# A change to a kernel

A Trainium2 kernel in raw Bass. Each change is traced through the code before it is run; then its result is given, and at the end why.

## The inputs

The reference program's inputs, by name, type and shape:

~~~text
L0_attn_x: float32 [4, 512, 256]
L0_attn_Wq_down: float32 [256, 48]
L0_attn_q_norm_w: float32 [48]
L0_attn_Wq_up: float32 [48, 2048]
L0_attn_Wq_rope: float32 [256, 1024]
L0_attn_Wkv_down: float32 [256, 64]
L0_attn_kv_norm_w: float32 [64]
L0_attn_Wk_up: float32 [64, 2048]
L0_attn_Wv_up: float32 [64, 2048]
L0_attn_Wk_rope: float32 [256, 1024]
L0_attn_Wout: float32 [2048, 256]
L0_ffn_gate_w: float32 [16, 256]
L0_ffn_W1: float32 [16, 176, 256]
L0_ffn_W2: float32 [16, 256, 176]
L0_ffn_W3: float32 [16, 176, 256]
L0_ffn_Ws1: float32 [352, 256]
L0_ffn_Ws2: float32 [256, 352]
L0_ffn_Ws3: float32 [352, 256]
L0_c: float32 [4, 256]
L0_wmod: float32 [256, 1536]
~~~

## The kernel

This version passes the check below. Parts that the changes do not touch are left out, as marked.

~~~python
from contextlib import ExitStack
import math
import numpy as np
import concourse.bass as bass
from concourse import mybir
F32 = mybir.dt.float32
F32R = mybir.dt.float32r
F16 = mybir.dt.float16
I32 = mybir.dt.int32
U32 = mybir.dt.uint32
ALU = mybir.AluOpType
ACT = mybir.ActivationFunctionType
AX_X = mybir.AxisListType.X
P = 128
NB, SEQ, D = 4, 512, 256
TB = SEQ // P
NT = NB * TB
KD = D // P
H, HD, RD = 16, 128, 64
QL, KL = 48, 64
# ... lines 21 to 24 left out
E, TOPK, EG, TOPG = 16, 4, 4, 2
# ... lines 26 to 34 left out
CYCLE = 4
# ... lines 36 to 42 left out
UNITS = H * TB
PAIRS = H // 2
AHEAD = 3
MAX_AHEAD = 2 * TB
SPARE = P - RD - QL
LATENTS = KL + QL
# ... lines 49 to 70 stand in the diff
assert AUX_N % 2 == 0
ASIDE = 1
LOGIT_ORDER = [b for b in range(NB) if b != ASIDE] + [ASIDE]
PADS = SLOT_TILES // NB
assert PADS * NB == SLOT_TILES
def program(nc, x, cT, wmod, wdn, wqup, wkup, wvup, wout, wrope, trig, eye, qnw_bc, kvw, kvw2, wgate, w13, w2,
            route, out):
    ctx = ExitStack()
    with ctx:
        def sb(name, shape, dt=F32):
            return ctx.enter_context(nc.sbuf_tensor(name, shape, dt))
        def sem(name):
            return ctx.enter_context(nc.semaphore(name))
# ... lines 84 to 101 left out
        def sb2(name, shape, dt=F32):
            return attention.enter_context(nc.sbuf_tensor(name, shape, dt))
# ... lines 104 to 116 left out
        lat_st = sb2("lat_st", [P, 2, 2, SEQ], F32R)
# ... lines 118 to 120 left out
        qk = sb2("qk", [P, RING, 2, 2, SEQ], F32R)
# ... lines 122 to 135 left out
        h_hl = sb1("h_hl", [P, 2, KD, SEQ], F32R)
# ... lines 137 to 150 left out
        h_f = sb1("h_f", [P, KD, SEQ])
        gabs, gsgn = h_f[:, 0, :], h_f[:, 1, :]
        wvup_s = sb1("wvup_s", [P, H, KL])
        kvw2_s = sb1("kvw2_s", [P, 1])
        xn = halves[:, 1, 0:2 * TB * D].rearrange("p (a t d) -> p a t d", a=2, t=TB)
        dsq = mod_o[:].rearrange("p a w n -> p (a w n)")[:, 0:2 * TB * (QL + KL)].rearrange("p (t n) -> p t n", t=2 * TB)
        def h_slot(b):
            return h_st if b == 0 else h_hl
        def ab_used(ab):
            return ab[0:KL].rearrange("p (h c) -> p h c", h=H)[:, :, 0:QL]
        def lat_slot(b):
# ... lines 162 to 169 stand in the diff
        p_hi = sb2("p_hi", [P, TB, SEQ], F16)
        p_lo = sb2("p_lo", [P, TB, SEQ], F16)
        oT = sb2("oT", [P, 2, 2, SEQ], F32R)
        y_gate = sb2("y_gate", [P, 2, 2, D])
# ... lines 174 to 234 left out
        ld_a, ld_b, ld_c, ld_d, ld_m, ld_v = (sem(n) for n in ("ld_a", "ld_b", "ld_c", "ld_d", "ld_m", "ld_v"))
        ld_x = [sem(f"ld_x{b}") for b in range(NB)]
        dve_c, pool_c = sem("dve_c"), sem("pool_c")
        c_exp, c_sil, mod_mm, mod_ev = sem("c_exp"), sem("c_sil"), sem("mod_mm"), sem("mod_ev")
        ab_mm, ab_ev = sem("ab_mm"), sem("ab_ev")
        m_mm, m_ev, g_mm, g_ev = sem("m_mm"), sem("m_ev"), sem("g_mm"), sem("g_ev")
        wr_h, wr_l, ab_h, ab_l = sem("wr_h"), sem("wr_l"), sem("ab_h"), sem("ab_l")
        zeroed = sem("zeroed")
        p_stat, p_rstd, p_xn, p_tr, p_h, p_hhi, p_hlo = (sem(n) for n in
            ("p_stat", "p_rstd", "p_xn", "p_tr", "p_h", "p_hhi", "p_hlo"))
        p_dn, p_ssq, p_rms, p_ncq, p_ctr, p_chi, p_clo, p_st, p_cst = (sem(n) for n in
            ("p_dn", "p_ssq", "p_rms", "p_ncq", "p_ctr", "p_chi", "p_clo", "p_st", "p_cst"))
        p_dnev = sem("p_dnev")
        staged_h, staged_l, p_st0 = sem("staged_h"), sem("staged_l"), sem("p_st0")
        filled = [sem("filled0"), sem("filled1")]
        s_score, s_max, s_exp, s_mm, s_sh, s_pv, s_norm, s_rinv = (sem(n) for n in
            ("s_score", "s_max", "s_exp", "s_mm", "s_sh", "s_pv", "s_norm", "s_rinv"))
        s_pl, v_h, v_l, log_set = (sem(n) for n in ("s_pl", "v_h", "v_l", "log_set"))
# ... lines 253 to 260 stand in the diff
        padded, pad_set, sent, masked, counted, listed, indexed, extended = (sem(n) for n in
            ("padded", "pad_set", "sent", "masked", "counted", "listed", "indexed", "extended"))
        z_x, z_hi, z_lo, z_h, z_sl, z_g, z_gt, z_gTc, z_y, z_zg = (sem(n) for n in
            ("z_x", "z_hi", "z_lo", "z_h", "z_sl", "z_g", "z_gt", "z_gTc", "z_y", "z_zg"))
        e_go, f_centred, f_h2p = sem("e_go"), sem("f_centred"), sem("f_h2p")
        z_now = sem("z_now")
        e_mul, e_sel, e_idx, e_yc = (sem(n) for n in ("e_mul", "e_sel", "e_idx", "e_yc"))
        ld_s = [sem(f"ld_s{j}") for j in range(CYCLE)]
        e_put = [sem(f"e_put{j}") for j in range(CYCLE)]
        ld_y = [sem(f"ld_y{j}") for j in range(PARTS_AHEAD)]
        y_half, y_sum, y_gat, y_add = sem("y_half"), sem("y_sum"), sem("y_gat"), sem("y_add")
        mb_st = [sem("mb_st0"), sem("mb_st1")]
        mb_ld = [sem("mb_ld0"), sem("mb_ld1")]
        ld_ws, ld_ws2, ld_w = sem("ld_ws"), sem("ld_ws2"), sem("ld_w")
        w_h, w_l, f_stat, f_rstd, f_h2, f_tr, f_h2T, f_lg, f_sg = (sem(n) for n in
            ("w_h", "w_l", "f_stat", "f_rstd", "f_h2", "f_tr", "f_h2T", "f_lg", "f_sg"))
        e_x, e_hi, e_lo, e_h, e_sl, e_g, e_gt, e_gTc, e_y = (sem(n) for n in
            ("e_x", "e_hi", "e_lo", "e_h", "e_sl", "e_g", "e_gt", "e_gTc", "e_y"))
        block = ctx.enter_context(nc.Block())
        def aux_count(i, k):
            return k + 1 if i is None else AUX_N * i + len(AUX_FIRST) + k + 1
        def aux_home(i, k):
            return aux_bank[(k if i is None else len(AUX_FIRST) + k) % 2]
        def read_out(i, t):
            if t[0] == "sh":
                return s_sh, head_count(i, t[1]) + 1
# ... lines 287 to 293 stand in the diff
        def head_count(i, s):
            return s if i is None else H * i + s
        def pair_count(i, r):
# ... lines 297 to 302 stand in the diff
            k = 0
            for u in range(UNITS):
                for t in AUX_AT[u]:
                    yield u, k, t
                    k += 1
        AUX_K = {t: k for u, k, t in aux_tasks()}
        def prep_batch(i, r):
            return i if r < PAIRS else (i + 1) % NB
# ... lines 311 to 322 left out
        def expert_steps(engine, step, look_up=None):
# ... lines 324 to 345 left out
        def _(sp):
# ... lines 347 to 349 left out
            for b in range(NB):
                sp.dma_start(xa[:, TB * (b + 1):TB * (b + 2), :],
                             x[SEQ * b:SEQ * (b + 1)].rearrange("(t p) d -> p t d", p=P)).then_inc(ld_x[b], 16)
# ... lines 353 to 359 left out
            def store_inputs(b):
                sp.wait_ge(p_hhi, b + 1)
                sp.wait_ge(p_hlo, b + 1)
                sp.dma_start(h_dram[b], h_slot(b)[:].bitcast(F32).rearrange("p a k t -> p (a k t)"))\
                    .then_inc(p_st0 if b == 0 else p_st, 16)
# ... lines 365 to 373 left out
            def stage_inputs(b):
                sp.dma_start(h_st[:].bitcast(F32).rearrange("p a k t -> p (a k t)"),
                             h_dram[bass.ds(b, 1)].rearrange("b p n -> (b p) n")).then_inc(staged_h, 16)
            def stage_latents(b, par):
# ... lines 378 to 403 stand in the diff
                sp.dma_start(lat_dram[b], lat_slot(b).bitcast(F32).rearrange("p a t -> p (a t)"))\
                    .then_inc(p_st0 if b == 0 else p_cst, 16)
# ... lines 406 to 409 left out
            store_latents(0)
            for b in range(2):
# ... lines 412 to 421 stand in the diff
            for q in mb_st:
# ... lines 423 to 444 stand in the diff
                    sp.wait_ge(*modulated(b - 2))
                sp.dma_start(modb[:, b % 2].rearrange("p a n -> p (a n)"), mod_dram[b]).then_inc(mb_ld[b % 2], 16)
                if b == 0:
# ... lines 448 to 485 left out
        def _(pe):
# ... lines 487 to 546 left out
            def aux(i, k, t):
                dst = aux_home(i, k)
                if i is None and k >= 2:
                    pe.wait_ge(*read_out(None, AUX_FIRST[k - 2]))
                elif i is not None and k >= 2:
                    pe.wait_ge(*read_out(i, (LAST if isinstance(i, int) else AUX_LIST)[k - 2]))
                elif i is not None:
                    kind, s = AUX_LIST[AUX_N - 2 + k]
                    pe.wait_ge(*read_out(i, (kind, s - (H if kind == "sh" else PAIRS))))
                if t[0] == "pr":
# ... lines 557 to 560 left out
                    of = slice(w * P, (w + 1) * P)
# ... lines 562 to 564 left out
                elif t[0] == "kl":
                    r = t[1]
                    if i is not None and r == PAIRS:
                        pe.wait_ge(staged_l, 16 * (i + 1))
                    g = r % PAIRS
                    par = 0 if i is None else prep_batch(i, r) % 2
# ... lines 571 to 573 left out
                elif t[0] == "sh":
                    s = t[1]
                    pe.wait_ge(s_max, (0 if i is None else UNITS * i) + TB * (s + 1))
                    for q in range(TB):
                        at = (TB * s + q) % MAXES
                        mm = pe.transpose(dst[0:1, q * P:(q + 1) * P], nmax[:, at:at + 1], ident[:])
                elif t[0] == "ot":
                    p = t[1]
                    pe.wait_ge(s_norm, H * i + 2 * p + 4)
                    for q in range(TB):
                        mm = pe.transpose(dst[:, q * P:(q + 1) * P], o_tok[:, p % 2, q, :], ident[:])
                else:
                    _, g, n = t
                    if n == 0:
                        pe.wait_ge(s_ol, pair_count(i, 2 * g + 1) + 3)
                    g2 = 2 * g % PAIRS
                    for q in range(2):
                        for pp in range(2):
                            tok = slice((2 * n + q) * P, (2 * n + q + 1) * P)
                            mm = mm3(dst[:, q * D:(q + 1) * D], oT[:, pp, 0, tok], oT[:, pp, 1, tok],
                                     mout[:, 0, g2 + pp, :],
                                     mout[:, 1, g2 + pp, :], pp == 0, pp == 1)
# ... lines 596 to 603 stand in the diff
                    pe.wait_ge(s_max, k - 1)
                pe.matmul(max_bank[q % 2][:], qk[:, s % RING, 0, 0, q * P:(q + 1) * P], qk[:, s % RING, 1, 0, :],
                          start=True, stop=True).then_inc(s_mm, 1)
# ... lines 607 to 612 stand in the diff
                elif w >= 2:
                    pe.wait_ge(s_exp, w - 1)
                tok = slice(c * P, (c + 1) * P)
                mm3(score_bank[w % 2][:], qk[:, s % RING, 1, 0, tok], qk[:, s % RING, 1, 1, tok],
                    qk[:, s % RING, 0, 0, :], qk[:, s % RING, 0, 1, :], True, True).then_inc(s_score, 1)
            def weigh_values(i, u):
                s, c = u // TB, u % TB
                pe.wait_ge(s_pl, UNITS * i + u + 1)
                if c == 0:
                    pe.wait_ge(s_norm, H * i + s + 1)
                for q in range(TB):
                    tok = slice(q * P, (q + 1) * P)
                    for n, (p, a) in enumerate(((p_hi, 0), (p_lo, 0), (p_hi, 1))):
                        mm = pe.matmul(out_bank[s % 2][:, q * VW:(q + 1) * VW], p[:, c, tok],
                                       vals[:, bass.ds(i * TB + c, 1), a, :].rearrange("p t n -> p (t n)"),
# ... lines 628 to 634 left out
            pe.wait_ge(wr_l, 1)
# ... lines 636 to 646 left out
            for q in range(4):
                if q >= 2:
                    pe.wait_ge(m_ev, q - 1)
                for pr in range(2 * q, 2 * q + 2):
                    for s in range(2):
                        mm = pe.matmul(out_bank[q % 2][s * KL:(s + 1) * KL, (pr % 2) * D:(pr % 2 + 1) * D],
                                       wvup_s[:, 2 * pr + s, :], wout_s[:, 2 * pr + s, :], start=True, stop=True)
                mm.then_inc(m_mm, 1)
# ... lines 655 to 669 stand in the diff
                    weigh_values(i, u)
                    score_max(i, u + MAX_AHEAD)
                    for t in AUX_AT[u]:
                        if t[0] == "sh":
                            aux(i, AUX_K[t], t)
                    score(i, u + AHEAD)
                    for t in AUX_AT[u]:
                        if t[0] != "sh":
                            aux(i, AUX_K[t], t)
            for k, t in enumerate(LAST):
                aux(NB, k, t)
            pe.wait_ge(s_x, PAIRS * NB + 4)
# ... lines 682 to 691 left out
            def logits(n):
# ... lines 693 to 695 left out
                for t in range(TB):
                    at = (LOGIT_ORDER[n] * TB + t) * E
# ... lines 698 to 717 left out
            def shared_position(t, par):
# ... lines 719 to 727 left out
                def turn(u, c):
                    if not within(u, NT):
                        return
                    pe.wait_ge(z_g, 2 * u + c + 1)
                    if not (static(u) and u == 0):
                        pe.wait_ge(z_gTc, 2 * u + c - 1)
                    turn_gated(c).then_inc(z_gt, 1)
# ... lines 735 to 784 left out
            def expert_position(n, j, experts):
# ... lines 786 to 799 left out
                if within(n + 2, SLOT_TILES):
                    m, par = n + 2, j % 2
# ... lines 802 to 809 left out
                if within(n + 1, SLOT_TILES):
                    m, par = n + 1, (j + 1) % 2
# ... lines 812 to 831 left out
        def _(dve):
# ... lines 833 to 868 left out
            def latents(b):
# ... lines 870 to 885 left out
            def split_latents(b):
# ... lines 887 to 889 left out
                dve.tensor_tensor(lat_slot(b)[:, 1, :], max_bank[b % 2][:], lat_slot(b)[:, 0, :].bitcast(F32),
                                  ALU.subtract).then_inc(p_clo, 1)
            statistics(0)
            dve.wait_ge(c_sil, 1)
            dve.tensor_copy(csil_bc[:].rearrange("p k b n -> p (k b) n"), csil[:].rearrange("p k b -> p (k b)")
                            .unsqueeze(2).to_broadcast([P, KD * NB, P])).then_inc(c_sil, 1)
# ... lines 896 to 919 left out
            for z in range(2):
                dve.wait_ge(ab_mm, z + 1)
                dve.scalar_tensor_tensor(
                    out=ab_f[:, z * 8 * QL:(z + 1) * 8 * QL].rearrange("p (h c) -> p h c", h=8),
                    in0=out_bank[z][0:KL, 0:8 * QL].rearrange("p (h c) -> p h c", h=8), scalar=kvw_s[:, 0:1],
                    in1=qnwb_s[:].unsqueeze(1).to_broadcast([KL, 8, QL]), op0=ALU.mult, op1=ALU.mult).then_inc(ab_ev, 1)
# ... lines 926 to 929 left out
            dve.tensor_tensor(wr_lo[:].rearrange("p k g n -> p (k g n)"), wr_raw,
                              wr_hi[:].bitcast(F32).rearrange("p k g n -> p (k g n)"), ALU.subtract).then_inc(wr_l, 1)
# ... lines 932 to 947 left out
            def value_weights():
                for q in range(4):
                    dve.wait_ge(m_mm, q + 1)
                    pair = slice(2 * q, 2 * q + 2)
                    dve.wait_ge(m_h, q + 1)
                    dve.scalar_tensor_tensor(out=mout[:, 1, pair, :], in0=out_bank[q % 2][:].rearrange("p (a n) -> p a n", a=2),
                                             scalar=kvw2_s[:, 0:1], in1=mout[:, 0, pair, :].bitcast(F32),
                                             op0=ALU.mult, op1=ALU.subtract).then_inc(m_ev, 1)
            dve.memset(o_tok[:, 1], 0.0).then_inc(s_norm, 1)
            dve.memset(vals[:, :, 0, KL:], V_UP)
            dve.memset(idle[:, 2:3], 0.0).then_inc(s_ol, 1)
            dve.memset(vals[:, :, 1, KL:], 0.0).then_inc(s_norm, 1)
# ... lines 960 to 975 stand in the diff
                    .then_inc(s_ol, 1)
            def gated(i, k, t):
                _, g, n = t
                dve.wait_ge(aux_done, aux_count(i, k))
                dve.wait_ge(s_x, op_count(i, g, n) + 1)
                dve.tensor_tensor(y_gate[:, n], aux_home(i, k)[:].rearrange("p (q n) -> p q n", q=2),
                                  gate[:, bass.ds(out_slot(i, g), 1), 0, :].to_broadcast([P, 2, D]),
                                  ALU.mult).then_inc(s_yg, 1)
            def row_max(i, k):
                q = k % TB
                dve.wait_ge(s_mm, (0 if i is None else UNITS * i) + k + 1)
                dve.tensor_reduce(nmax[:, k % MAXES:k % MAXES + 1], max_bank[q % 2][:], AX_X, ALU.max, negate=True)\
                    .then_inc(s_max, 1)
            def normalise(i, s):
                dve.wait_ge(s_pv, UNITS * i + TB * (s + 1))
                of_head = out_bank[s % 2][:, 0:TB * VW].rearrange("p (q c) -> p q c", q=TB)
                dve.reciprocal(rinv[:, s % 2, :].unsqueeze(2), of_head[:, :, KL:KL + 1]).then_inc(s_rinv, 1)
                dve.wait_ge(s_rinv, H * i + s + 1)
                hh = s % 2
                dve.tensor_tensor(o_tok[:, (s // 2) % 2, :, hh * KL:(hh + 1) * KL], of_head[:, :, 0:KL],
                                  rinv[:, s % 2, :].unsqueeze(2).to_broadcast([P, TB, KL]), ALU.mult).then_inc(s_norm, 1)
            dve.wait_ge(p_hhi, NB)
            dve.wait_ge(p_hlo, NB)
            turn(None, 0, AUX_FIRST[0])
            row_modulations(0)
            split_latents(2)
# ... lines 1002 to 1020 stand in the diff
            dve.wait_ge(v_h, 1)
            dve.scalar_tensor_tensor(out=vals[:, :, 1, 0:KL], in0=lat[:, :, 0:KL], scalar=V_UP, in1=vals[:, :, 0, 0:KL],
# ... lines 1023 to 1042 stand in the diff
                for t in range(first_b * TB, last_b * TB):
                    ins = dve.bn_stats(bst2[:, t, :], xa[:, TB + t, :])
                chain(ins)
# ... lines 1046 to 1048 left out
            dve.wait_ge(s_x, PAIRS * NB + 2)
            second_statistics(0, NB - 1)
            low_outputs(NB, 0, -1)
            gated(NB, 1, LAST[1])
            gated(NB, 2, LAST[2])
            dve.wait_ge(s_x, PAIRS * NB + 4)
# ... lines 1055 to 1061 stand in the diff
                for t in range(b * TB, (b + 1) * TB):
                    ins = dve.tensor_scalar(h2[:, t, 0:D], xa[:, TB + t, :], mv2[:, t, 0:1], rstd2[:, t:t + 1],
                                            ALU.subtract, ALU.mult)
# ... lines 1065 to 1069 left out
                chain(dve.tensor_tensor(rows, rows, modb[:, b % 2, 1:2, :].to_broadcast([P, TB, D]), ALU.mult))
                dve.tensor_tensor(rows, rows, modb[:, b % 2, 0:1, :].to_broadcast([P, TB, D]), ALU.add).then_inc(f_h2, 1)
            dve.wait_ge(w_h, 1)
            dve.tensor_tensor(w_lo[:, E:], w_raw[:, E:], w_hi[:, E:].bitcast(F32), ALU.subtract).then_inc(w_l, 1)
# ... lines 1074 to 1123 left out
            dve.tensor_tensor(h2[:, :, X_DEST:], rank, token_s.unsqueeze(2).to_broadcast([P, NT, E]), ALU.add).then_inc(extended, 1)
# ... lines 1125 to 1213 left out
            def expert_position(n, j):
                if within(n + 3, SLOT_TILES):
                    m, jm = n + 3, (j + 3) % CYCLE
                    dve.wait_ge(ld_s[jm], 16 * (over(m, CYCLE) + 1))
                    dve.tensor_tensor(chosen_by[:, jm], xs[:, jm, X_W:].rearrange("p (a e) -> p a e", a=2),
                                      owner[:, bass.ds(m, 1), :].to_broadcast([P, 2, E]), ALU.mult).then_inc(e_mul, 1)
# ... lines 1220 to 1222 left out
                    dve.tensor_tensor(x_hl[:, jm % 2, 1, :], x_bank[jm % 2][:, 0:D], x_hl[:, jm % 2, 0, :].bitcast(F32),
                                      ALU.subtract).then_inc(e_lo, 1)
                    dve.wait_ge(e_mul, m + 1)
                    dve.tensor_reduce(sel[:, jm], chosen_by[:, jm], AX_X, ALU.add).then_inc(e_sel, 1)
                if within(n + 2, SLOT_TILES):
                    m, jm, par = n + 2, (j + 2) % CYCLE, j % 2
# ... lines 1229 to 1234 left out
                    dve.scalar_tensor_tensor(out=g_s[:, par, :], in0=h_bank[par][:, FI:2 * FI], scalar=sel[:, jm, 0:1],
                                             in1=sl[:, par, :], op0=ALU.mult, op1=ALU.mult).then_inc(e_g, 1)
# ... lines 1237 to 1239 left out
                if within(n + 1, SLOT_TILES):
                    m, par = n + 1, (j + 1) % 2
# ... lines 1242 to 1244 left out
                    dve.tensor_copy(gT[:, par].rearrange("p c t -> p (c t)"), g_bank[par][0:FC, 0:2 * P]).then_inc(e_gTc, 1)
# ... lines 1246 to 1261 left out
        def _(act):
            act.wait_ge(ld_a, 48)
            act.activation(cexp[:], cT_s[:], ACT.Exp, scale=-1.0).then_inc(c_exp, 1)
            def split_latents(b):
                act.wait_ge(p_ctr, b + 1)
                if b > 1:
                    act.wait_ge(p_cst, 16 * (b - 1))
                act.activation(lat_slot(b)[:, 0], max_bank[b % 2][:], ACT.Copy).then_inc(p_chi, 1)
            for b in range(NB):
                act.wait_ge(p_h, KD * (b + 1))
                if b > 1:
                    act.wait_ge(p_st, 16 * (b - 1))
                act.activation(h_slot(b)[:, 0], h_f[:], ACT.Copy).then_inc(p_hhi, 1)
# ... lines 1275 to 1277 left out
            act.activation(wr_hi[:].rearrange("p k g n -> p (k g n)"), wr_raw, ACT.Copy).then_inc(wr_h, 1)
            act.wait_ge(ab_ev, 2)
            act.activation(ab_used(ab_hi), ab_f[:].rearrange("p (h c) -> p h c", h=H), ACT.Copy).then_inc(ab_h, 1)
            act.wait_ge(p_st, 16 * (NB - 1))
            split_latents(1)
            split_latents(2)
            split_latents(3)
# ... lines 1285 to 1298 stand in the diff
            def exponentials(i, u):
                act.wait_ge(s_score, (0 if i is None else UNITS * i) + u + 1)
                act.activation(p_hi[:, u % TB, :], score_bank[u % 2][:], ACT.Exp, bias=log_up[:, 0:1], scale=SCALE)
                if i is not None:
                    act.wait_ge(s_pl, UNITS * i + u - 1)
                elif u >= 2:
                    act.wait_ge(s_pl, u - 1)
# ... lines 1306 to 1344 stand in the diff
                act.wait_ge(f_lg, n + 1)
                act.activation(sg[:, b * TB:(b + 1) * TB, :], bank[(2, 5)[n % 2]][:, b * TB * E:(b + 1) * TB * E]
                               .rearrange("p (t e) -> p t e", t=TB), ACT.Exp, scale=-1.0).then_inc(f_sg, 1)
            for n in range(NB):
# ... lines 1349 to 1351 left out
                for k in range(KD):
                    ins = act.activation(h2T[:, n % 2, k, :], bank[(0, 3)[n % 2] + k][:], ACT.Copy)
# ... lines 1354 to 1358 left out
            act.activation(w_hi[:, E:], w_raw[:, E:], ACT.Copy).then_inc(w_h, 1)
# ... lines 1360 to 1362 left out
            def fetch(t):
                act.activation(x_now[:], h2[:, bass.ds(t, 1), 0:D].rearrange("p a n -> p (a n)"), ACT.Copy).then_inc(z_now, 1)
            fetch(0)
            def shared_position(t, par):
                if within(t + 2, NT):
# ... lines 1368 to 1370 left out
                    act.activation(x_hl[:, par, 0, :], x_bank[par][:, 0:D], ACT.Copy).then_inc(z_hi, 1)
# ... lines 1372 to 1379 left out
                if within(t, NT):
                    if static(t) and t == 0:
                        act.wait_ge(ld_w, 64)
                    act.activation(w_hi[:, bass.ds(t, 1)].rearrange("p a k n -> p (a k n)"),
                                   w_raw[:, bass.ds(t, 1)].rearrange("p a k n -> p (a k n)"), ACT.Copy).then_inc(w_h, 1)
            shared_steps(act, shared_position)
            def expert_position(n, j):
                if within(n + 3, SLOT_TILES):
                    m, par = n + 3, (j + 3) % 2
# ... lines 1389 to 1393 left out
                    act.activation(x_hl[:, par, 0, :], x_bank[par][:, 0:D], ACT.Copy).then_inc(e_hi, 1)
                if within(n + 2, SLOT_TILES):
                    m, par = n + 2, j % 2
# ... lines 1397 to 1401 left out
                    act.activation(sl[:, par, :], h_bank[par][:, 0:FI], ACT.Silu).then_inc(e_sl, 1)
                if within(n, SLOT_TILES):
# ... lines 1404 to 1406 left out
                    act.activation(ys[:, j], y_bank[j % 2][:, 0:D], ACT.Copy).then_inc(e_yc, 1)
            expert_steps(act, expert_position)
        @block.gpsimd
        def _(pool):
# ... lines 1411 to 1415 left out
            pool.memset(xa[:, 0:TB, :], 0.0).then_inc(s_x, 1)
            pool.memset(idle[:, 0:1], 0.0).then_inc(s_x, 1)
# ... lines 1418 to 1425 left out
            pool.memset(lat[:, :, LATENTS:], 0.0).then_inc(zeroed, 1)
# ... lines 1427 to 1430 left out
            def split_inputs(b):
                pool.wait_ge(p_hhi, b + 1)
                if b > 1:
                    pool.wait_ge(p_st, 16 * (b - 1))
                pool.tensor_tensor(h_slot(b)[:, 1].rearrange("p k t -> p (k t)"), h_f[:].rearrange("p k t -> p (k t)"),
                                   h_slot(b)[:, 0].bitcast(F32).rearrange("p k t -> p (k t)"), ALU.subtract).then_inc(p_hlo, 1)
# ... lines 1437 to 1450 left out
            def rotate(i, r):
                pool.wait_ge(s_turn, 2 * pair_count(i, r) + 2)
                pool.tensor_tensor(turns[:, 0, 0], turns[:, 0, 0], turns[:, 1, 0], ALU.subtract).then_inc(s_eo, 1)
                pool.tensor_tensor(turns[:, 0, 1], turns[:, 0, 1], turns[:, 1, 1], ALU.add).then_inc(s_eo, 1)
            def add_rows(i, t):
                _, g, n = t
                c = op_count(i, g, n)
                pool.wait_ge(s_yg, c + 1)
                pool.wait_ge(s_x, c + 2)
                pool.tensor_tensor(idle[:, 1:2], mhalf[:, 0:1], mhalf[:, 0:1], ALU.add)
# ... lines 1461 to 1488 stand in the diff
            def second_deviations(n, tiles):
                pool.wait_ge(f_stat, n + 1)
                chain(pool.tensor_scalar(ve2[:, tiles], mv2[:, tiles, 1], EPS_LN, None, ALU.add))
                pool.tensor_tensor(rstd2[:, tiles], ve2[:, tiles], mhalf[:, 0:tiles.stop - tiles.start], ALU.pow).then_inc(f_rstd, 1)
            second_deviations(0, slice(0, (NB - 1) * TB))
            add_rows(NB, LAST[1])
            add_rows(NB, LAST[2])
            second_deviations(1, slice((NB - 1) * TB, NT))
            rows = h2[:, ASIDE * TB:(ASIDE + 1) * TB, 0:D]
            pool.wait_ge(mb_ld[ASIDE % 2], 16)
            pool.wait_ge(f_centred, 1)
            chain(pool.tensor_tensor(rows, rows, modb[:, ASIDE % 2, 1:2, :].to_broadcast([P, TB, D]), ALU.mult))
            pool.tensor_tensor(rows, rows, modb[:, ASIDE % 2, 0:1, :].to_broadcast([P, TB, D]), ALU.add).then_inc(f_h2p, 1)
# ... lines 1502 to 1538 left out
def lay_out(inputs):
    a = {k: np.asarray(v) for k, v in inputs.items()}
    def rows(w, n):
# ... lines 1542 to 1583 left out
~~~

## The check

Each version is built for the chip and then run in the instruction-level simulator with its race detector on. The run must end, and the outputs must be finite and agree with the reference within bounds. A version can fail by a data race, a semaphore race, a deadlock, NaN or inf, wrong values, a read of memory that it has not written, or a refusal by the build. The simulator fills memory that was never written with NaN and refuses most reads of bytes that still belong to an earlier tile.

## Change 1, to the kernel above

~~~diff
--- before.py
+++ after.py
@@ -49,22 +49,23 @@
 VW = KL + 2
 MAXES = 2 * TB
 RING = 4
-FILLS = 12
+FILLS = 10
+LEAD = 3
 P_UP, V_UP = 1024.0, 1024.0
 def aux_plan():
     at = {u: [] for u in range(UNITS)}
     for s in range(H):
         at[TB * s].append(("sh", s + 1))
     for p in range(PAIRS):
-        at[8 * p].append(("pr", 0, p + 2))
-        at[8 * p + 1].append(("pr", 1, p + 2))
-        at[8 * p + 2].append(("kl", p + 2))
+        at[8 * p].append(("pr", 0, p + LEAD))
+        at[8 * p + 1].append(("pr", 1, p + LEAD))
+        at[8 * p + 2].append(("kl", p + LEAD))
         at[8 * p + 5].append(("ot", p - 1))
     for g in range(PAIRS // 2):
         for n in range(2):
             at[16 * g + 7 + n].append(("op", g - 1, n))
     return at
-AUX_FIRST = [("pr", 0, 0), ("pr", 1, 0), ("kl", 0), ("pr", 0, 1), ("pr", 1, 1), ("kl", 1), ("sh", 0)]
+AUX_FIRST = [t for r in range(LEAD) for t in (("pr", 0, r), ("pr", 1, r), ("kl", r))] + [("sh", 0)]
 AUX_AT = aux_plan()
 AUX_LIST = [t for u in range(UNITS) for t in AUX_AT[u]]
 AUX_N = len(AUX_LIST)
@@ -162,8 +163,8 @@
             return lat_st[:, 0] if b == 0 else lat_hl
         first.close()
         turns = sb2("turns", [P, 2, 2, SEQ])
-        eo_hl = sb2("eo_hl", [P, 2, 2, SEQ], F32R)
-        kl_hl = sb2("kl_hl", [P, 2, SEQ], F32R)
+        rows_f = sb2("rows_f", [P, 2, 2, 2, SEQ])
+        kl_f = sb2("kl_f", [P, SEQ])
         nmax = sb2("nmax", [P, MAXES])
         rinv = sb2("rinv", [P, 2, TB])
         p_f = sb2("p_f", [P, 2, SEQ])
@@ -253,8 +254,8 @@
         spared, spare_c = sem("spared"), sem("spare_c")
         aux_done = sem("aux_done")
         s_ol, m_h = sem("s_ol"), sem("m_h")
-        s_turn, s_eo, s_eoh, s_eol, s_klh, s_kll, s_ot, s_yg, s_x = (sem(n) for n in
-            ("s_turn", "s_eo", "s_eoh", "s_eol", "s_klh", "s_kll", "s_ot", "s_yg", "s_x"))
+        s_turn, s_eo, s_hi, s_lo, s_kl, q_lat, s_ot, s_yg, s_x = (sem(n) for n in
+            ("s_turn", "s_eo", "s_hi", "s_lo", "s_kl", "q_lat", "s_ot", "s_yg", "s_x"))
         stored, mb_mm, mb_ev, ld_f = (sem(n) for n in
             ("stored", "mb_mm", "mb_ev", "ld_f"))
         ld_w2 = sem("ld_w2")
@@ -287,7 +288,7 @@
             if t[0] == "pr":
                 return s_turn, 2 * pair_count(i, t[2]) + t[1] + 1
             if t[0] == "kl":
-                return s_kll, pair_count(i, t[1]) + 1
+                return s_kl, pair_count(i, t[1]) + 1
             if t[0] == "ot":
                 return s_ol, pair_count(i, t[1]) + 3
             return s_yg, op_count(i, t[1], t[2]) + 1
@@ -297,6 +298,8 @@
             return r if i is None else PAIRS * i + r
         def fills(i, r):
             return 16 * FILLS * ((r // 2 if i is None else (PAIRS // 2) * i + r // 2) + 1)
+        def of_rows(x):
+            return slice(0, P) if x else slice(RD, P)
         def op_count(i, g, n):
             return PAIRS * i + 2 * (g + 1) + n
         def aux_tasks():
@@ -378,26 +381,26 @@
                 sp.dma_start(lat_st[:].bitcast(F32).rearrange("p z a t -> p z (a t)")[:, bass.ds(par, 1), :],
                              lat_dram[bass.ds(b, 1)].rearrange("b p n -> p b n")).then_inc(staged_l, 16)
             def fill(i, r):
-                done, base = filled[r % 2], 2 * (r % 2)
-                par = 0 if i is None else prep_batch(i, r) % 2
-                if i is None:
-                    sp.wait_ge(*((m_mm, 4) if r else (wr_l, 1)))
-                else:
-                    sp.wait_ge(s_score, UNITS * i + 8 * (r - 1))
-                latents = lat_st[KL:LATENTS].bitcast(F32).rearrange("p z a t -> p z (a t)")[:, bass.ds(par, 1), :]
-                qk_f, eo_f, kl_f = qk[:].bitcast(F32), eo_hl[:].bitcast(F32), kl_hl[:].bitcast(F32)
-                for h in range(2):
-                    sp.dma_start(qk_f[SPARE:RD, base + h, 0].rearrange("p a t -> p (a t)").unsqueeze(1), latents).then_inc(done, 16)
-                sp.wait_ge(s_kll, pair_count(i, r) + 1)
-                for h in range(2):
-                    sp.dma_start(qk_f[SPARE:RD, base + h, 1], kl_f[h * KL:h * KL + QL]).then_inc(done, 16)
+                done, z = filled[r % 2], r % 2
                 for w in range(2):
-                    sp.wait_ge(s_eol, 2 * pair_count(i, r) + w + 1)
+                    sp.wait_ge(s_eo, 2 * pair_count(i, r) + w + 1)
                     for x in range(2):
                         for h in range(2):
-                            rows = slice(RD + 32 * w, RD + 32 * (w + 1))
-                            of = slice(32 * (2 * x + h), 32 * (2 * x + h + 1))
-                            sp.dma_start(qk_f[rows, base + h, x], eo_f[of, w]).then_inc(done, 16)
+                            sp.dma_start(rows_f[RD + 32 * w:RD + 32 * (w + 1), z, x, h],
+                                         turns[32 * (2 * x + h):32 * (2 * x + h + 1), 0, w]).then_inc(done, 16)
+                    if w == 0:
+                        sp.wait_ge(s_kl, pair_count(i, r) + 1)
+                        for h in range(2):
+                            sp.dma_start(rows_f[SPARE:RD, z, 1, h], kl_f[h * KL:h * KL + QL]).then_inc(done, 16)
+            def fill_latents(i, s):
+                par = 0 if i is None else (i + 1) % 2
+                latents = lat_st[KL:LATENTS].bitcast(F32).rearrange("p z a t -> p z (a t)")[:, bass.ds(par, 1), :]
+                if i is None:
+                    sp.wait_ge(*((m_mm, 4) if s >= 2 else (wr_l, 1)))
+                else:
+                    sp.wait_ge(s_score, UNITS * i + TB * (s - RING + 1))
+                sp.dma_start(qk[SPARE:RD, s % RING, 0].bitcast(F32).rearrange("p a t -> p (a t)").unsqueeze(1), latents)\
+                    .then_inc(q_lat, 16)
             def store_latents(b):
                 sp.wait_ge(p_chi, b + 1)
                 sp.wait_ge(p_clo, b + 1)
@@ -412,10 +415,15 @@
                 store_modulations(b)
                 store_latents(2 + b)
             store_modulations(2)
+            fill_latents(None, 0)
+            fill_latents(None, 1)
             fill(None, 0)
             store_modulations(3)
             store_inputs(0)
             fill(None, 1)
+            fill_latents(None, 2)
+            fill_latents(None, 3)
+            fill(None, 2)
             sp.wait_ge(p_st, 16 * (NB - 1))
             sp.wait_ge(p_cst, 16 * (NB - 1))
             sp.wait_ge(p_st0, 32)
@@ -423,22 +431,29 @@
                 sp.wait_ge(q, 32)
             sp.wait_ge(pad_set, 3)
             with sp.Fori(0, NB) as i:
-                sp.wait_ge(filled[0], fills(i, 0))
-                sp.wait_ge(filled[1], fills(i, 1))
+                sp.wait_ge(q_lat, 16 * RING * (i + 1))
                 sp.wait_ge(aux_done, aux_count(i, 0))
                 stage_latents((i + 1) % NB, (i + 1) % 2)
-                for r in range(2, PAIRS - 1):
+                for r in range(LEAD, PAIRS - 1):
                     fill(i, r)
                 sp.wait_ge(aux_done, aux_count(i, AUX_K[("pr", 1, PAIRS - 1)]))
                 stage_inputs((i + 1) % NB)
-                for r in range(PAIRS - 1, PAIRS + 2):
-                    fill(i, r)
+                fill(i, PAIRS - 1)
+                fill(i, PAIRS)
+                sp.wait_ge(staged_l, 16 * (i + 1))
+                fill_latents(i, H)
+                fill(i, PAIRS + 1)
+                fill_latents(i, H + 1)
+                fill_latents(i, H + 2)
+                fill(i, PAIRS + 2)
+                fill_latents(i, H + 3)
                 sp.dma_start(slots[bass.ds(i * (PADS * P), PADS * P)].rearrange("(s p) n -> p s n", p=P),
                              pad[:].unsqueeze(1).to_broadcast([P, PADS, XW])).then_inc(padded, 16)
             sp.wait_ge(staged_h, 16 * NB)
             sp.wait_ge(staged_l, 16 * NB)
+            sp.wait_ge(q_lat, 16 * RING * (NB + 1))
             for z in range(2):
-                sp.wait_ge(filled[z], 16 * FILLS * (NB * PAIRS // 2 + 1))
+                sp.wait_ge(filled[z], fills(NB, LEAD - 1 - (LEAD - 1 - z) % 2))
             sp.wait_ge(s_x, PAIRS * NB + 4)
             for b in range(NB):
                 if b >= 2:
@@ -596,8 +611,10 @@
                 mm.then_inc(aux_done, 1)
             def score_max(i, k):
                 s, q = k // TB, k % TB
-                if q == 0 and s % 2 == 0:
-                    pe.wait_ge(filled[(s // 2) % 2], fills(i, s // 2))
+                if q == 0:
+                    pe.wait_ge(s_hi, 2 * (head_count(i, s) + 1))
+                    if s % H < RING:
+                        pe.wait_ge(q_lat, 16 * (RING * ((0 if i is None else i) + s // H) + s % H + 1))
                 if i is not None:
                     pe.wait_ge(s_max, UNITS * i + k - 1)
                 elif k >= 2:
@@ -607,6 +624,7 @@
             def score(i, w):
                 s, c = w // TB, w % TB
                 if c == 0:
+                    pe.wait_ge(s_lo, 2 * (head_count(i, s) + 1))
                     pe.wait_ge(s_sh, head_count(i, s) + 1)
                 if i is not None:
                     pe.wait_ge(s_exp, UNITS * i + w - 1)
@@ -655,15 +673,15 @@
             pe.wait_ge(p_clo, NB)
             pe.wait_ge(g_ev, NB)
             pe.wait_ge(mb_ev, NB)
-            pe.wait_ge(spared, 1)
+            pe.wait_ge(spared, 2)
             for k in range(MAX_AHEAD):
                 score_max(None, k)
             aux(None, len(AUX_FIRST) - 1, AUX_FIRST[-1])
             for w in range(AHEAD):
                 score(None, w)
             pe.wait_ge(m_ev, 4)
-            pe.wait_ge(s_kll, 2)
-            pe.wait_ge(spared, 3)
+            pe.wait_ge(s_kl, LEAD)
+            pe.wait_ge(spared, 4)
             pe.wait_ge(v_l, 1)
             with pe.Fori(0, NB) as i:
                 for u in range(UNITS):
@@ -960,16 +978,16 @@
             def turn(i, k, t):
                 _, w, r = t
                 src = aux_home(i, k)
+                if w == 0 and (i is not None or r > 0):
+                    dve.wait_ge(filled[(r - 1) % 2], fills(i, r - 1))
                 dve.wait_ge(aux_done, aux_count(i, k))
                 dve.tensor_tensor(turns[:, w, w], src[:], trig_s[:, 0], ALU.mult)
                 dve.tensor_tensor(turns[:, w, 1 - w], src[:], trig_s[:, 1], ALU.mult).then_inc(s_turn, 1)
-            def low_rotary(i, r, w):
-                dve.wait_ge(s_eoh, 2 * pair_count(i, r) + w + 1)
-                dve.tensor_tensor(eo_hl[:, w, 1, :], turns[:, 0, w], eo_hl[:, w, 0, :].bitcast(F32), ALU.subtract)\
-                    .then_inc(s_eol, 1)
-            def low_latents(i, k, r):
-                dve.wait_ge(s_klh, pair_count(i, r) + 1)
-                dve.tensor_tensor(kl_hl[:, 1, :], aux_home(i, k)[:], kl_hl[:, 0, :].bitcast(F32), ALU.subtract).then_inc(s_kll, 1)
+            def low_rows(i, s, x):
+                rows = of_rows(x)
+                dve.wait_ge(s_hi, 2 * head_count(i, s) + 2 - x)
+                dve.tensor_tensor(qk[rows, s % RING, x, 1, :], rows_f[rows, (s // 2) % 2, x, s % 2, :],
+                                  qk[rows, s % RING, x, 0, :].bitcast(F32), ALU.subtract).then_inc(s_lo, 1)
             def low_outputs(i, k, p):
                 dve.wait_ge(s_ot, pair_count(i, p) + 2)
                 dve.tensor_tensor(oT[:, p % 2, 1, :], aux_home(i, k)[:], oT[:, p % 2, 0, :].bitcast(F32), ALU.subtract)\
@@ -1002,19 +1020,20 @@
             turn(None, 1, AUX_FIRST[1])
             row_modulations(1)
             split_latents(3)
-            low_latents(None, 2, 0)
-            low_rotary(None, 0, 0)
-            low_rotary(None, 0, 1)
             row_modulations(2)
             turn(None, 3, AUX_FIRST[3])
             row_modulations(3)
             turn(None, 4, AUX_FIRST[4])
-            low_latents(None, 5, 1)
-            low_rotary(None, 1, 0)
-            low_rotary(None, 1, 1)
+            for s in range(2):
+                low_rows(None, s, 1)
+                low_rows(None, s, 0)
+            turn(None, 6, AUX_FIRST[6])
+            turn(None, 7, AUX_FIRST[7])
             for q in mb_st:
                 dve.wait_ge(q, 32)
             value_weights()
+            low_rows(None, 2, 1)
+            low_rows(None, 2, 0)
             for k in range(MAX_AHEAD):
                 row_max(None, k)
             dve.tensor_scalar(vals[:, :, 0, 0:KL], lat[:, :, 0:KL], V_UP, None, ALU.mult).then_inc(v_h, 1)
@@ -1023,20 +1042,16 @@
                                      op0=ALU.mult, op1=ALU.subtract).then_inc(v_l, 1)
             with dve.Fori(0, NB) as i:
                 for u in range(UNITS):
-                    r = u // 8 + 2
                     row_max(i, u + MAX_AHEAD)
-                    for t in AUX_AT[u]:
+                    if u % TB in (1, 2):
+                        low_rows(i, u // TB + LEAD, 2 - u % TB)
+                    for t in (AUX_AT[u - 1] if u > 0 else ()):
                         if t[0] == "pr":
                             turn(i, AUX_K[t], t)
                         if t[0] == "op":
                             gated(i, AUX_K[t], t)
-                    if u % 8 == 3:
-                        low_rotary(i, r, 0)
-                    if u % 8 == 4:
-                        low_rotary(i, r, 1)
-                        low_latents(i, AUX_K[("kl", r)], r)
                     if u % 8 == 6:
-                        low_outputs(i, AUX_K[("ot", r - 3)], r - 3)
+                        low_outputs(i, AUX_K[("ot", u // 8 - 1)], u // 8 - 1)
                     if u % TB == TB - 1:
                         normalise(i, u // TB)
             def second_statistics(first_b, last_b):
@@ -1055,7 +1070,7 @@
             dve.wait_ge(s_norm, H * NB + 2)
             second_statistics(NB - 1, NB)
             for z in range(2):
-                dve.wait_ge(filled[z], 16 * FILLS * (NB * PAIRS // 2 + 1))
+                dve.wait_ge(filled[z], fills(NB, LEAD - 1 - (LEAD - 1 - z) % 2))
             for b in range(NB):
                 dve.wait_ge(f_rstd, 2 if b == NB - 1 else 1)
                 rows = h2[:, b * TB:(b + 1) * TB, 0:D]
@@ -1285,14 +1300,18 @@
             def shift_row(i, k, s):
                 act.wait_ge(aux_done, aux_count(i, k))
                 act.activation(qk[0:1, s % RING, 0, 1, :], aux_home(i, k)[0:1, :], ACT.Copy).then_inc(s_sh, 1)
-            def staging_free(i, r):
-                act.wait_ge(filled[(r - 1) % 2], fills(i, r - 1))
-            def high_rotary(i, r, w):
-                act.wait_ge(s_eo, 2 * pair_count(i, r) + w + 1)
-                act.activation(eo_hl[:, w, 0, :], turns[:, 0, w], ACT.Copy).then_inc(s_eoh, 1)
-            def high_latents(i, k, r):
+            def key_latents(i, k, r):
+                if i is not None or r > 0:
+                    act.wait_ge(filled[(r - 1) % 2], fills(i, r - 1))
                 act.wait_ge(aux_done, aux_count(i, k))
-                act.activation(kl_hl[:, 0, :], aux_home(i, k)[:], ACT.Copy).then_inc(s_klh, 1)
+                act.activation(kl_f[:], aux_home(i, k)[:], ACT.Copy).then_inc(s_kl, 1)
+            def high_rows(i, s, x):
+                rows = of_rows(x)
+                if x:
+                    act.wait_ge(filled[(s // 2) % 2], fills(i, s // 2))
+                    if i is not None:
+                        act.wait_ge(s_score, UNITS * i + TB * (s - RING + 1) + 1)
+                act.activation(qk[rows, s % RING, x, 0, :], rows_f[rows, (s // 2) % 2, x, s % 2, :], ACT.Copy).then_inc(s_hi, 1)
             def high_outputs(i, k, p):
                 act.wait_ge(aux_done, aux_count(i, k))
                 act.activation(oT[:, p % 2, 0, :], aux_home(i, k)[:], ACT.Copy).then_inc(s_ot, 1)
@@ -1306,39 +1325,38 @@
                 act.activation(p_f[:, u % 2, :], score_bank[u % 2][:], ACT.Exp, bias=log_up[:, 0:1], scale=SCALE)\
                     .then_inc(s_exp, 1)
             act.wait_ge(p_cst, 16 * (NB - 1))
-            high_latents(None, 2, 0)
-            for w in range(2):
-                high_rotary(None, 0, w)
-            staging_free(None, 1)
-            high_latents(None, 5, 1)
-            for w in range(2):
-                high_rotary(None, 1, w)
+            key_latents(None, 2, 0)
+            key_latents(None, 5, 1)
+            act.wait_ge(spared, 1)
+            for s in range(2):
+                high_rows(None, s, 1)
+                high_rows(None, s, 0)
+            key_latents(None, 8, 2)
             for q in mb_st:
                 act.wait_ge(q, 32)
             for q in range(4):
                 act.wait_ge(m_mm, q + 1)
                 act.activation(mout[:, 0, 2 * q:2 * q + 2, :], out_bank[q % 2][:].rearrange("p (a n) -> p a n", a=2),
                                ACT.Copy, scale=kvw2_s[:, 0:1]).then_inc(m_h, 1)
-            act.wait_ge(spared, 1)
+            act.wait_ge(spared, 2)
+            high_rows(None, 2, 1)
+            high_rows(None, 2, 0)
             shift_row(None, len(AUX_FIRST) - 1, 0)
             act.wait_ge(log_set, 1)
             for u in range(AHEAD):
                 exponentials(None, u)
-            act.wait_ge(spared, 2)
             with act.Fori(0, NB) as i:
                 for u in range(UNITS):
-                    r = u // 8 + 2
                     if u % TB == 0:
                         shift_row(i, AUX_K[("sh", u // TB + 1)], u // TB + 1)
                     exponentials(i, u + AHEAD)
-                    if u % 8 == 2:
-                        staging_free(i, r)
-                        high_rotary(i, r, 0)
+                    if u % TB in (1, 2):
+                        high_rows(i, u // TB + LEAD, 2 - u % TB)
                     if u % 8 == 3:
-                        high_rotary(i, r, 1)
-                        high_latents(i, AUX_K[("kl", r)], r)
+                        r = u // 8 + LEAD
+                        key_latents(i, AUX_K[("kl", r)], r)
                     if u % 8 == 5:
-                        high_outputs(i, AUX_K[("ot", r - 3)], r - 3)
+                        high_outputs(i, AUX_K[("ot", u // 8 - 1)], u // 8 - 1)
             high_outputs(NB, 0, -1)
             def gate_exponentials(n):
                 b = LOGIT_ORDER[n]
@@ -1461,28 +1479,31 @@
                 rows = xa[:, bass.ds(out_slot(i, g) * TB + 2 * n, 2), :]
                 pool.tensor_tensor(rows, rows, y_gate[:, n], ALU.add).then_inc(s_x, 1)
             def spare_rows(z):
-                of = qk[:, 2 * z:2 * z + 2].bitcast(F32)
-                pool.memset(of[0:SPARE], 0.0).then_inc(spare_c, 1)
-                pool.wait_ge(spare_c, z + 1)
-                pool.memset(of[0:1, :, 1, 0, :], 1.0).then_inc(spared, 1)
+                pool.memset(qk[0:SPARE, 2 * z:2 * z + 2, 0].bitcast(F32), 0.0).then_inc(spared, 1)
+            def key_rows():
+                pool.memset(rows_f[0:SPARE, :, 1], 0.0).then_inc(spare_c, 1)
+                pool.wait_ge(spare_c, 1)
+                pool.memset(rows_f[0:1, :, 1], 1.0).then_inc(spared, 1)
             def low_probs(i, u):
                 pool.wait_ge(s_exp, (0 if i is None else UNITS * i) + u + 1)
                 pool.tensor_tensor(p_lo[:, u % TB, :], p_f[:, u % 2, :], p_hi[:, u % TB, :], ALU.subtract).then_inc(s_pl, 1)
             pool.wait_ge(wr_h, 1)
             pool.wait_ge(wr_l, 1)
+            key_rows()
+            rotate(None, 0)
             spare_rows(0)
-            rotate(None, 0)
             rotate(None, 1)
             pool.wait_ge(m_mm, 4)
             spare_rows(1)
+            rotate(None, 2)
             pool.memset(oT[:, 0].bitcast(F32), 0.0).then_inc(spared, 1)
             for u in range(AHEAD):
                 low_probs(None, u)
             with pool.Fori(0, NB) as i:
                 for u in range(UNITS):
                     low_probs(i, u + AHEAD)
-                    if u % 8 == 1:
-                        rotate(i, u // 8 + 2)
+                    if u % 8 == 2:
+                        rotate(i, u // 8 + LEAD)
                     for t in AUX_AT[u]:
                         if t[0] == "op":
                             add_rows(i, t)
~~~

### Trace

1. Hunks in order.
- Constants: FILLS 12→10, LEAD=3, AUX_FIRST grows from 7 to 10 tasks, and `pr`/`kl` shift to p+3.
- Buffers: `eo_hl`, `kl_hl` become `rows_f` (16 KiB per partition) and `kl_f` (2 KiB).
- Semaphores: s_hi, s_lo, s_kl, q_lat replace s_eoh, s_eol, s_klh, s_kll.
- Helpers: `read_out` for `kl`, and `of_rows`.
- SP: `fill` writes `rows_f`; the new `fill_latents` writes `qk[SPARE:RD, slot, 0]` and increments q_lat; prologue, loop and tail waits change.
- PE: `score_max` waits s_hi and q_lat; `score` waits s_lo; spared and s_kl values change.
- DVE: `turn` waits filled; `low_rows` is new; loop order changes.
- ACT: `key_latents` and `high_rows` are new.
- Pool: `key_rows`, `spare_rows` and the place of `rotate` change.

2. FILLS. Each `fill` issues 2·2·2 = 8 rotary DMAs plus 2 for `kl_f`, so 10. Pair 0 ends at filled[0]=160. The tail gives `fills(4,2)`=160·18 for z=0 (even pairs 0..34, 18 of them) and `fills(4,1)`=160·17 for z=1 (odd pairs 1..33, 17). Counts agree.

3. Can pair r+2 help meet a wait on filled for pair r? `turn` with w=0 waits for the full count of r-1 before writing `turns`, and `fill(r)` waits for s_eo of r. So pair r+1 issues nothing until r has landed whole. Every wait on filled is for a whole batch. Closed.

4. `turns` and `kl_f` reuse. `turn(…,0,r)` and `key_latents(r)` both wait `filled[(r-1)%2]`, so the DMA readers have finished. The w=1 halves were read by `rotate(r-1)`, which precedes s_eo and hence those DMAs. Holds.

5. `rows_f` reuse: `fill(r+2)` overwrites half z with no wait on `s_hi` or `s_lo`. Take p=0: pair 3 overwrites z=1, used by heads 2 and 3. Head 3's `low_rows` run at u=1 and 2, and at u=2 the call precedes `turn(("pr",1,3))`. That turn's s_turn releases `rotate`, whose s_eo releases the fill. `low_rows` itself waited on s_hi. At p=7, pair 10 follows heads 16 and 17 in the same way. In the prologue `turn(None,6,…)` follows `low_rows` of heads 0 and 1. The Trainium skill's engine pages give VectorE a strict FIFO queue, and `rotate` waits for the later op's completion. Closed.

6. First writes of `rows_f`. Partitions 0:16 of x=1 come from `key_rows` (row 0 = 1.0, the rest 0), 16:64 from `kl_f`, 64:128 from `turns`. ACT waits spared≥1 and filled before `high_rows`. For x=0 only 64:128 is read. `qk` x=0 rows 0:16 come from `spare_rows`; PE waits spared 2 for slots 0 and 1, then 4 before slots 2 and 3. All bytes have writers.

7. Counts. `high_rows` raises s_hi to 2h+1 for x=1 and 2h+2 for x=0; `low_rows` waits 2h+2-x, matching. `score_max` needs 2(h+1). ACT writes head s=u//4+3 at u%4=1, waiting s_score≥64i+4(s-3)+1, which is past the last score of head s-4. For u=1, s=3, i=0 the need is 1, and three scores already exist. `score_max` for s=3 comes at u=4. No cycle here.

8. Auxiliary banks. AUX_FIRST of 10 puts loop k=0 on bank 0, last used by `("kl",2)`; `pe.wait_ge(s_kl, LEAD)` covers it. Bank 1 was used by `("sh",0)`, and k=0 waits s_sh≥1 before k=1 is reached. AUX_N=16+16+8+8+8=56, even. Prologue PE lines emitting the AUX_FIRST tasks are left out; no conclusion is drawn from them.

9. The new semaphore q_lat. SP issues
`fill_latents(None, 0)`
`fill_latents(None, 1)`
Both wait only `wr_l`≥1, so they are issued back to back, each `.then_inc(q_lat, 16)`. Nothing makes the second wait for the first. PE at k=0, s=0 runs `pe.wait_ge(q_lat, 16 * (RING * (... ) + s % H + 1))`, that is q_lat≥16. Which increments may meet that? DMA 0 writes slot 0, DMA 1 writes slot 1. The Trainium skill's DMA page says each DMA's 16 arrives as separate engine completions, that two DMAs in flight on one semaphore can fill each other's count, and that completion on one issuing queue is not FIFO. So ≥16 can be met by DMA 1's increments while part of `qk[16:64, 0, 0]` is still unwritten.

10. Is it closed by another PE wait? s_hi≥2 comes after filled[0] reaches 160; those DMAs were issued later on SP but say nothing of q_lat's DMAs landing. `spared`≥2 comes from Pool memsets. `sp.wait_ge(q_lat, 64)` stands on SP at loop entry, and PE's prologue does not depend on it. Not closed.

11. Middle trip. `fill_latents(i,H+1)` waits s_score 64i+56, and `fill_latents(i,H+2)` follows directly with 64i+60. PE at u=60 reaches `score_max` for s=17 with s_score already able to be 60 or more, and waits q_lat≥16(4(i+1)+2). For i=0 that is 96, which DMA H+2's increments can help reach. `("None",2)` and `("None",3)` have the same shape, against the wait of 48. The fault repeats in every trip. By contrast the passing code in places waits for whole totals (`p_st0`) or gives loads their own semaphores (`ld_x[b]`, `ld_s[j]`).

12. Other reads of q_lat: the SP waits 64(i+1) and 64·5=320 are totals of 4+16=20 DMAs, so those are sound. Reuse of `lat_st` through `stage_latents` follows the total and `aux_done`. Fine.

13. Space grows by 18-12=6 KiB in this scope; the total cannot be formed, as most allocations are left out. Whether `rows_f` overlays earlier weights is decided by left-out allocations too. New compute operands start at partitions 0 or 64.

14. Weighing. Handshakes on filled, turns, rows_f and qk reuse hold, with no cycle in the printed lines. Intermediate waits on q_lat, with neighbouring DMAs in flight on the same semaphore, are present and do not need a rare schedule to be ambiguous. The underlying symptom would be stale or unwritten `qk` rows, but the ambiguous wait is what a race detector would be expected to report first. A detector that assumed queue order would let it through, which leaves some chance of a pass.

Verdict before the run: it fails with a semaphore race (chance of passing: 17 in 100).

### Result

The version failed with a data race.

~~~text
RaceCondition: Single-core race (core 0)
WRITE(rows_f) without proper synchronization with prior op READ(h_hl) that updates p_st to 48, but this WRITE only waited on p_st >= 32. The prior op is SDMA packets on HWDGE queue of SP (qSPDynamicHW) engines 0,1,2,3,4,5,6,7,8,9,10,11,12,13,14,15 (#18 on engine 0).
Prior Instruction I-76 :  SP DMACopy wait:S[p_hlo]>=4 out=[dt.float32@h_dram_set+786432:[[2048, 128], [1, 2048]]] in=[dt.float32@h_hl_set:[[2048, 128], [1, 2048]]] queue=qSPDynamicHW mode=Copy oob_is_err=True cce_op=AluOpType.bypass single_packet=False ant_dge_precooked=True  update:S[p_st]+=16
Current Instruction I-7008 :  PL Memset wait:S[wr_l]>=1 out=[dt.float32@rows_f_set+1024:[[4096, 16], [2048, 2], [1, 1024]]] mode=Const constant=0  update:S[spare_c]++1
~~~

## Trying a fix

The message sets I-7008, the Pool memset of `rows_f` in `key_rows`, against I-76, the SP DMA of `store_inputs(3)`, still reading `h_hl`. `h_hl` belongs to the scope closed by `first.close()`, and `rows_f` reuses its bytes. Stores 1 to 3 raise `p_st` to 48; Pool's last wait, in `split_inputs(3)`, is 16·(3-1)=32. The change moved the first write there from ACT, behind waits for `p_st` and `p_cst`, to Pool. Both totals must precede `key_rows`; `rotate` and `s_eo` then carry them to the first `fill` DMAs. That `lat_hl` needs `p_cst` is likely; its place is left out. Separately, the `q_lat` fault of trace steps 9 to 11 stands: its partial counts need one semaphore per ring slot.

~~~diff
--- before.py
+++ after.py
@@ -255,6 +255,7 @@
         aux_done = sem("aux_done")
         s_ol, m_h = sem("s_ol"), sem("m_h")
-        s_turn, s_eo, s_hi, s_lo, s_kl, q_lat, s_ot, s_yg, s_x = (sem(n) for n in
-            ("s_turn", "s_eo", "s_hi", "s_lo", "s_kl", "q_lat", "s_ot", "s_yg", "s_x"))
+        s_turn, s_eo, s_hi, s_lo, s_kl, s_ot, s_yg, s_x = (sem(n) for n in
+            ("s_turn", "s_eo", "s_hi", "s_lo", "s_kl", "s_ot", "s_yg", "s_x"))
+        q_lat = [sem(f"q_lat{j}") for j in range(RING)]
         stored, mb_mm, mb_ev, ld_f = (sem(n) for n in
             ("stored", "mb_mm", "mb_ev", "ld_f"))
@@ -401,5 +402,5 @@
                     sp.wait_ge(s_score, UNITS * i + TB * (s - RING + 1))
                 sp.dma_start(qk[SPARE:RD, s % RING, 0].bitcast(F32).rearrange("p a t -> p (a t)").unsqueeze(1), latents)\
-                    .then_inc(q_lat, 16)
+                    .then_inc(q_lat[s % RING], 16)
             def store_latents(b):
                 sp.wait_ge(p_chi, b + 1)
@@ -432,5 +433,6 @@
             sp.wait_ge(pad_set, 3)
             with sp.Fori(0, NB) as i:
-                sp.wait_ge(q_lat, 16 * RING * (i + 1))
+                for q in q_lat:
+                    sp.wait_ge(q, 16 * (i + 1))
                 sp.wait_ge(aux_done, aux_count(i, 0))
                 stage_latents((i + 1) % NB, (i + 1) % 2)
@@ -452,5 +454,6 @@
             sp.wait_ge(staged_h, 16 * NB)
             sp.wait_ge(staged_l, 16 * NB)
-            sp.wait_ge(q_lat, 16 * RING * (NB + 1))
+            for q in q_lat:
+                sp.wait_ge(q, 16 * (NB + 1))
             for z in range(2):
                 sp.wait_ge(filled[z], fills(NB, LEAD - 1 - (LEAD - 1 - z) % 2))
@@ -615,5 +618,5 @@
                     pe.wait_ge(s_hi, 2 * (head_count(i, s) + 1))
                     if s % H < RING:
-                        pe.wait_ge(q_lat, 16 * (RING * ((0 if i is None else i) + s // H) + s % H + 1))
+                        pe.wait_ge(q_lat[s % RING], 16 * ((0 if i is None else i) + s // H + 1))
                 if i is not None:
                     pe.wait_ge(s_max, UNITS * i + k - 1)
@@ -1490,4 +1493,6 @@
             pool.wait_ge(wr_h, 1)
             pool.wait_ge(wr_l, 1)
+            pool.wait_ge(p_st, 16 * (NB - 1))
+            pool.wait_ge(p_cst, 16 * (NB - 1))
             key_rows()
             rotate(None, 0)
~~~

Pool now writes `rows_f` only after every store from the closed scope, and `store_latents(3)` depends on no later Pool step in the printed lines, so no cycle is expected. Each `q_lat[j]` rises by 16 in the prologue and 16 per trip, ending at 80, with one DMA in flight. The risks are three more semaphores, a left-out dependence on `rotate`, and other closed buffers under `rows_f` or the shifted tensors after it, such as `wvup_s`. A pass is somewhat more likely than not. Chance of passing: 57 in 100.

The patched version passed the check.

The pass confirms that the patch closes the reported race, and it cures the fault; it was not run on a chip. Neither the `p_cst` wait nor the `q_lat` split was tested alone. "Both totals must precede" is shown for `p_st` only, and `p_cst` rests on left-out lines. "Pool's last wait" is its last for `p_st`; `wr_h` and `wr_l` follow. That the `q_lat` fault of steps 9 to 11 stands is true except at slots 0 and 1 in the prologue, as shown below, and one semaphore per ring slot is one cure, not the only one. Given up: any overlap of `key_rows` with the last stores.

## Why change 1 failed

This write needs a wait that covers the DMA's prior read of the same bytes, as the message states. Reaching `wr_h` gives none: ACT issues the `wr_hi` copy before its own `act.wait_ge(p_st, 16 * (NB - 1))`. The memset waits for `wr_l` as well, and the message still credits it with no more than `p_st` >= 32. In the old kernel ACT first wrote `eo_hl` behind that wait, and Pool's early memset went to `qk`.

A chip could be harmed too. The DMA page in the Trainium skill says that data movement is known finished only at the full count, so the memset could overwrite bytes of `h_hl` before the store has read them, and `h_dram[3]` would then hold wrong values.

The trace in hindsight. Step 6 named `key_rows` as the writer but checked only its readers, never what those bytes held before. Step 13 dismissed "Whether `rows_f` overlays earlier weights" as left out. Exact addresses are unprinted, yet `h_hl = sb1(...)`, `first.close()` and the later `sb2` call showed possible reuse.

Step 10 is false for slots 0 and 1. The DMA page says that the semaphore write lands after every earlier write of its SDMA engine. Here 48 and 32 partitions both give k=16, so `filled[0]` at 160 covers those latents. Slot 2 is not covered: head 2 waits for pair 1, filled before `fill_latents(None, 2)`, and the wait of 48 can be helped by slot 3's DMA. Step 11's waits stay ambiguous too. So the waits of step 14 begin to be ambiguous at slot 2's wait of 48; those for slots 0 and 1 in the prologue are not, since both counts have landed once `filled[0]` is at 160. The reuse handshakes that step 14 lists do hold; it leaves out the first write of `rows_f` against the closed scope. The verdict named the wrong kind of race. The `q_lat` fault was not run on its own. The patched version lacks it: `.then_inc(q_lat[s % RING], 16)` with the matching PE wait gives each slot its own count.

To carry over. When a change adds a buffer after a scope is closed, or gives it a new first writer, check that the writer's waits or explicit drains, directly or through a semaphore that another engine raises after its own wait or drain, cover the last accesses by DMAs and engines to the closed scope's bytes beneath the buffer; here Pool had waited for 32 where 48 was the total.
